# A change to a kernel

A Trainium2 kernel in raw Bass. Each change is traced through the code before it is run; then its result is given, and at the end why.

## The inputs

From the reference program:

~~~python
kernel_name = 'mk_gnn_ffn_d4_gnn_r16_22e692'
~~~

The reference program's inputs, by name, type and shape:

~~~text
x: float32 [3125, 256]
src: int32 [50000]
dst: int32 [50000]
edge_attr_256: float32 [50000, 256]
L0_gnn_W: float32 [256, 8, 32]
L0_gnn_att_src: float32 [8, 32]
L0_gnn_att_dst: float32 [8, 32]
L0_gnn_bias: float32 [256]
L0_ffn_gate_w: float32 [256, 16]
L0_ffn_gate_b: float32 [16]
L0_ffn_w1: float32 [16, 256, 512]
L0_ffn_b1: float32 [16, 512]
L0_ffn_w2: float32 [16, 512, 256]
L0_ffn_b2: float32 [16, 256]
L0_ffn_gamma: float32 [256]
L0_ffn_beta: float32 [256]
L1_gnn_W: float32 [8, 256, 32]
L1_gnn_a_src: float32 [8, 32]
L1_gnn_a_dst: float32 [8, 32]
L1_ffn_Wr: float32 [256, 8]
L1_ffn_br: float32 [8]
L1_ffn_W1: float32 [8, 256, 512]
L1_ffn_b1: float32 [8, 512]
L1_ffn_W2: float32 [8, 512, 256]
L1_ffn_b2: float32 [8, 256]
L1_ffn_gamma: float32 [256]
L1_ffn_beta: float32 [256]
L2_gnn_W1: float32 [256, 8, 32]
L2_gnn_a_src1: float32 [8, 32]
L2_gnn_a_dst1: float32 [8, 32]
L2_gnn_b1: float32 [256]
L2_gnn_W2: float32 [256, 1, 256]
L2_gnn_a_src2: float32 [1, 256]
L2_gnn_a_dst2: float32 [1, 256]
L2_gnn_b2: float32 [256]
L2_ffn_W_gat: float32 [256, 16]
L2_ffn_att_src: float32 [4, 4]
L2_ffn_att_dst: float32 [4, 4]
L2_ffn_b_gat: float32 [16]
L2_ffn_ln_gamma: float32 [16]
L2_ffn_ln_beta: float32 [16]
L2_ffn_W1: float32 [4, 256, 512]
L2_ffn_b1: float32 [4, 512]
L2_ffn_W2: float32 [4, 512, 256]
L2_ffn_b2: float32 [4, 256]
L2_ffn_edge_index: int32 [2, 65536]
L3_gnn_Wq: float32 [256, 256]
L3_gnn_bq: float32 [256]
L3_gnn_Wk: float32 [256, 256]
L3_gnn_bk: float32 [256]
L3_gnn_Wv: float32 [256, 256]
L3_gnn_bv: float32 [256]
L3_gnn_We: float32 [256, 256]
L3_gnn_Ws: float32 [256, 256]
L3_gnn_bs: float32 [256]
L3_ffn_Wr: float32 [256, 8]
L3_ffn_br: float32 [8]
L3_ffn_W1: float32 [8, 256, 256]
L3_ffn_b1: float32 [8, 256]
L3_ffn_g1: float32 [8, 256]
L3_ffn_be1: float32 [8, 256]
L3_ffn_m1: float32 [8, 256]
L3_ffn_v1: float32 [8, 256]
L3_ffn_W2: float32 [8, 256, 256]
L3_ffn_b2: float32 [8, 256]
L3_ffn_g2: float32 [8, 256]
L3_ffn_be2: float32 [8, 256]
L3_ffn_m2: float32 [8, 256]
L3_ffn_v2: float32 [8, 256]
L3_ffn_Wo: float32 [8, 256, 256]
L3_ffn_bo: float32 [8, 256]
~~~

## The kernel

This version passes the check below. Parts that the changes do not touch are left out, as marked.

~~~python
import math
from contextlib import ExitStack
import numpy as np
import concourse.bass as bass
from concourse import mybir
F32 = mybir.dt.float32
BF16 = mybir.dt.bfloat16
I32 = mybir.dt.int32
U32 = mybir.dt.uint32
ALU = mybir.AluOpType
ACT = mybir.ActivationFunctionType
AX = mybir.AxisListType
P = 128
N_NODES = 3125
D = 256
DC = D // P
NT = -(-N_NODES // P)
NPAD = NT * P
LAST = N_NODES - (NT - 1) * P
N_EDGES = 50000
HEADS = 8
C = D // HEADS
ROW = D + HEADS
STEPS = (N_EDGES + NT * (P - 1)) // P + 1
BATCH = 8
# ... lines 26 to 28 left out
RUNE = RUN * P
NB = STEPS // BATCH
# ... lines 31 to 36 left out
EPAD = (STEPS + NT + 2) * P
NEG = -1.0e30
UN = 5
assert NT % UN == 0
CK = 16
NCK = STEPS // CK
GR = 4
MOE_E = 16
MOE_R = 4
PIECES = 3
MOE_T = (2 * NPAD + MOE_E * (P - 1)) // P
HC = C + 1
HW = HEADS * HC
RW = HW + HEADS
MWL = HW + HEADS
assert STEPS % (2 * CK) == 0 and CK * HEADS == P and CK == 4 * GR
class Phase:
    def __init__(self, nc, name):
        self.nc, self.name, self.stack = nc, name, ExitStack()
# ... lines 56 to 60 left out
    def sb(self, name, shape, dt=F32):
        return self.stack.enter_context(self.nc.sbuf_tensor(f"{self.name}_{name}", shape, dt))
    def psum(self, name, shape, dt=F32):
        return self.stack.enter_context(self.nc.psum_tensor(f"{self.name}_{name}", shape, dt))
    def sem(self, name):
        return self.stack.enter_context(self.nc.semaphore(f"{self.name}_{name}"))
class Chain:
    def __init__(self, eng, sem):
        self.eng, self.sem, self.n = eng, sem, 0
    def link(self, ins):
        ins.then_inc(self.sem, 1)
        self.n += 1
        self.eng.wait_ge(self.sem, self.n)
    def note(self, ins):
        ins.then_inc(self.sem, 1)
        self.n += 1
    def settle(self):
        self.eng.wait_ge(self.sem, self.n)
# ... lines 79 to 81 left out
    nc.all_engine_barrier(sems_to_clear=range(min(given_back), max(given_back) + 1))
def bcast(ap, n):
# ... lines 84 to 93 stand in the diff
            @block.gpsimd
            def _(pool):
                nc.gpsimd.memset(K.ident[:], 0.0).then_inc(ident_zero, 1)
                pool.wait_ge(ident_zero, 1)
                nc.gpsimd.affine_select(out=K.ident[:], in_=K.ident[:], compare_op=ALU.not_equal, fill=1.0,
                                        base=0, pattern=[[-1, P]], channel_multiplier=1).then_inc(ident_set, 1)
                nc.gpsimd.iota(col_i[:], [[1, P]], base=0, channel_multiplier=0).then_inc(iota_set, 1)
                nc.gpsimd.iota(row_i[:], [[1, 1]], base=0, channel_multiplier=1).then_inc(iota_set, 1)
# ... lines 102 to 108 stand in the diff
                nc.vector.tensor_copy(K.row[:], row_i[:])
                dve.wait_ge(ident_set, 1)
# ... lines 111 to 140 stand in the diff
        nt_i = ph.sb("nt_i", [P, NT], I32)
        nt_s = ph.sb("nt_s", [P, NT], I32)
# ... lines 143 to 146 left out
        kio_i = ph.sb("kio_i", [KP, G4], I32)
        kio = ph.sb("kio", [KP, G4])
        passed = ph.sb("passed", [KP, G4, NT])
        part = ph.sb("part", [KP, G4, NT])
        blk = ph.sb("blk", [KP, G4])
        e0 = ph.sb("e0", [KP, G4])
        end = ph.sb("end", [KP, G4])
# ... lines 154 to 166 stand in the diff
        rel = ph.sb("rel", [KP, G4, P])
        rel1 = ph.sb("rel1", [KP, G4, P])
        rel_b = ph.sb("rel_b", [KP, G4, P], BF16)
        idc = ph.sb("idc", [KP, G4, P])
        bad = ph.sb("bad", [KP, G4, P])
        edge2 = ph.sb("edge2", [1, 2])
# ... lines 173 to 214 stand in the diff
                sp.dma_start(step_blk.rearrange("o (g p) -> p (o g)", p=KP), blk_i[:]).then_inc(stepd, 16)
                sp.dma_start(step_e0.rearrange("o (g p) -> p (o g)", p=KP), e0_i[:]).then_inc(stepd, 16)
                sp.wait_ge(stepd, 32)
                sp.dma_start(K.blk_row[:], step_blk).then_inc(row0, 16)
                sp.dma_start(K.e0_row[:], step_e0).then_inc(row0, 16)
                sp.wait_ge(row0, 32)
# ... lines 221 to 224 left out
                sp.dma_start(keys_d[0, 1:1 + STEPS * P].rearrange("(g p e) -> p g e", p=KP, e=P), kx[:, :, 0:P]).then_inc(keyw, 16)
                sp.dma_start(K.rel_rows.rearrange("(g p) e -> p g e", p=KP), rel_b[:]).then_inc(relw, 16)
                sp.wait_ge(endw, 64)
                sp.dma_start(kx[:, :, P:P + 1], ends_d[0:1, 1:STEPS + 1].rearrange("o (g p) -> p g o", p=KP)).then_inc(nextin, 16)
# ... lines 229 to 265 stand in the diff
                ch.link(nc.vector.tensor_scalar(nt_i[:], cnt[:], float(P - 1), None, ALU.add))
                ch.link(nc.vector.tensor_scalar(nt_s[:], nt_i[:], 7, None, ALU.arith_shift_right))
# ... lines 268 to 278 left out
                ch.link(nc.vector.tensor_reduce(tmp4[:], part[:, :, 0:NT - 1], AX.X, ALU.add))
                ch.note(nc.vector.tensor_scalar(end[:], tmp4[:], cnt[0:KP, 0:1], None, ALU.add))
# ... lines 281 to 312 stand in the diff
                ch.link(nc.vector.tensor_scalar(rel[:], rel1[:], 1.0, None, ALU.subtract))
                ch.note(nc.vector.tensor_scalar(kx[:, :, 0:P], rows[:, :, 1, :], 3.0, None, ALU.add))
                ch.note(nc.vector.tensor_copy(rel_b[:], rel[:]))
                ch.note(nc.vector.tensor_scalar(bad[:], valid[:], 1.0, -NEG, ALU.subtract, ALU.mult))
                ch.settle()
# ... lines 318 to 351 stand in the diff
                    if n:
                        pe.wait_ge(tab_copied, n)
                    if frm is last:
                        pe.wait_ge(lready, 1)
# ... lines 356 to 366 left out
def row_scales(nc, dve, ch, var_ready, std_ready, eps, stat, mean, rstd, a, b, turn=1):
# ... lines 368 to 380 left out
def norm_and_transpose(nc, K, name, y, xn, xnT, norm=True):
# ... lines 382 to 421 left out
        self.nc, self.y, self.xn, self.xnT, self.eps, self.groups, self.ident = nc, y, xn, xnT, eps, groups, ident
# ... lines 423 to 435 left out
        at = slice(ts[0], ts[-1] + 1)
# ... lines 437 to 443 left out
        at = slice(self.groups[g][0], self.groups[g][-1] + 1)
# ... lines 445 to 457 left out
class Kept:
    def __init__(self, nc, stack):
        def sb(name, shape, dt=F32):
            return stack.enter_context(nc.sbuf_tensor(name, shape, dt))
# ... lines 462 to 470 left out
        self.last_t = sb("last_t", [P, STEPS])
        self.src_t = sb("src_t", [P, TAB], U32)
# ... lines 473 to 480 stand in the diff
        self.of_tile = sb("of_tile", [P, CK])
        self.of_head = sb("of_head", [P, HEADS])
        self.head_of = sb("head_of", [HEADS, CK, HEADS])
        self.keys_d = nc.dram_tensor("keys", (1, STEPS * P + 2), F32, kind="Internal").ap()
        self.e_rows = nc.dram_tensor("e_rows", (STEPS * P, D), F32, kind="Internal").ap()
        self.rel_rows = nc.dram_tensor("rel_rows", (STEPS, P), BF16, kind="Internal").ap()
def norm_project(nc, K, name, y, xn, xnT, norm, w_view, att, att_heads, h_rows, adp, own):
    with Phase(nc, name) as ph:
# ... lines 489 to 493 left out
        rest = ph.sb("rest", [P, NT, HEADS])
# ... lines 495 to 500 left out
            def _(pool):
                nc.gpsimd.memset(h[:, :, 0:HW].rearrange("p t (h c) -> p t h c", c=HC)[:, :, :, C], 1.0).then_inc(ones_set, 1)
# ... lines 503 to 582 left out
    return sum(len(w_view(c)) for c in range(DC)) + 2
class EdgeTerms:
    PER_CHUNK = 4
    WALKS = 4
    TILES = -(-N_EDGES // P)
    def __init__(self, walk, edge_attr, we, rows):
        own = self.PER_CHUNK * (NCK - 2)
        self.attr, self.we, self.rows = edge_attr, we, rows
        head = 2 if walk < self.WALKS - 1 else 1
        assert (self.WALKS - 1) * (2 + own) + own + 1 == self.TILES
        base = walk * (2 + own)
        self.first = base + (2 if head == 2 else 0)
        start = base if head == 2 else self.TILES - 1
        self.head = (start * P, min((start + head) * P, N_EDGES))
# ... lines 597 to 603 stand in the diff
    SL, PER = 3, 6
    assert (NCK - 2) % PER == 0 and PER % SL == 0 and PER % 2 == 0
    with Phase(nc, name) as ph:
# ... lines 607 to 641 left out
        ea_in = [ph.sem(f"ea_in{m}") for m in range(2)]
# ... lines 643 to 648 stand in the diff
         inits_made, maxed, max_turned, x_made, p_made, scaled, hot_near, hot_built, msg_built, w_placed, summed, added, dv) = (
# ... lines 650 to 652 left out
        with nc.Block() as block:
            @block.gpsimd
            def _(pool):
                for c in range(NCK):
                    for g in range(NG4):
# ... lines 658 to 665 left out
                        for u in range(g * GR, (g + 1) * GR):
                            nc.gpsimd.indirect_dma_start(out=stage[:, c % SL, u, :], out_offset=None, in_=h_rows,
                                                         in_offset=bass.IndirectOffsetOnAxis(ap=K.src_t[:, c * CK + u:c * CK + u + 1], axis=0)).then_inc(gathered[c % SL], 16)
            @block.sync
            def _(sp):
# ... lines 671 to 674 left out
                def store(c):
                    sp.wait_ge(e_kept, 2 * c + 3)
                    if c < 0:
                        frm, to = head_view(e_s, part.rows[part.head[0]:part.head[1], :])
                    else:
                        frm, to = e_s[:, c % 2], part.rows[part.edges(c), :].rearrange("(u p) d -> p u d", p=P)
                    sp.dma_start(to, frm).then_inc(e_stored[c % 2], 16)
                for c in range(NCK):
# ... lines 683 to 685 left out
                    if c == 0:
                        sp.dma_start(we[:], part.we.rearrange("(c p) f -> p c f", p=P)).then_inc(we_in, 16)
                        to, frm = head_view(ea, part.attr[part.head[0]:part.head[1], :])
                        sp.dma_start(to, frm).then_inc(ea_in[1], 16)
                    if c < NTERM:
                        if c >= 1:
                            sp.wait_ge(ea_turned, 2 * c - 1)
                        sp.dma_start(ea[:, c % 2], part.attr[part.edges(c), :].rearrange("(u p) d -> p u d", p=P)).then_inc(ea_in[c % 2], 16)
                    if 1 <= c < 2:
# ... lines 695 to 704 stand in the diff
                STEP = SEG2 + 2 + 2 + 2
# ... lines 706 to 711 left out
                def logits(c, j, i):
                    m = i % 2
                    dve.wait_ge(expanded, c + 1)
                    nc.vector.tensor_reduce(ad[:], ps_ad[:].rearrange("p k j h -> p k h j"), AX.X, ALU.add).then_inc(dv, 1)
                    dve.wait_ge(gathered[i % SL], j * (PER // SL * 16 * CK) + (i // SL * 16 * CK + 16 * CK))
                    dve.wait_ge(dv, c * STEP + 1)
                    nc.vector.tensor_tensor(z[:], stage[:, i % SL, :, HW:RW], ad[:], ALU.add).then_inc(dv, 1)
# ... lines 719 to 725 stand in the diff
                    nc.vector.tensor_tensor_scan(local[:, 0, :][:, ::-1], cut_r, lgT[:, ::-1], NEG, ALU.add, ALU.max).then_inc(dv, 1)
# ... lines 727 to 729 left out
                    nc.vector.tensor_tensor(placed[:], cols.unsqueeze(1).to_broadcast([P, CK, 2]), bcast(K.of_tile[:], 2), ALU.mult).then_inc(ends_made, 1)
                    add(2)
                    add(3)
                def tile_tops(c, i, add):
# ... lines 734 to 745 left out
                                            ALU.mult).then_inc(tops_spread, 1)
# ... lines 747 to 753 stand in the diff
                    add(0)
                    dve.wait_ge(dv, c * STEP + SEG2 + 5)
                    nc.vector.tensor_tensor_scan(fwd[:], cut_f, lgT, init[:, 0:1], ALU.add, ALU.max).then_inc(dv, 1)
                    add(1)
                    dve.wait_ge(f_made, c + 1)
                    nc.vector.scalar_tensor_tensor(f_diag[:], K.ident[0:HEADS, 0:HEADS], f[:], K.ident[0:HEADS, 0:HEADS], ALU.mult, ALU.subtract).then_inc(diag_made, 1)
# ... lines 760 to 782 left out
                def adds(c, g, blks):
                    def add(u):
# ... lines 785 to 789 left out
                        to = acc[:, bass.ds(blks[t], 1), :].rearrange("p a d -> p (a d)")
                        nc.vector.tensor_tensor(to, to, ps_sum[u][:], ALU.add).then_inc(added, 1)
                    return add
                def chunk(c, j, i, after):
# ... lines 794 to 807 left out
                    if after >= 2:
                        nodes_hot(c + 2, j, i + 2)
                    for u in range(GR):
                        adds(c, GR - 1, blks)(u)
                nc.vector.memset(top[:], NEG).then_inc(cleared, 1)
                nc.vector.memset(acc[:], 0.0).then_inc(cleared, 1)
                dve.wait_ge(cleared, 2)
                dve.sem_inc(added, GR)
                nodes_hot(0, 0, 0)
                logits(0, 0, 0)
                for step in (tile_ends, tile_tops, edge_maxima):
# ... lines 819 to 824 stand in the diff
                chunk(NCK - 2, (NCK - 2) // PER, 0, 1)
# ... lines 826 to 987 left out
    _, ids = nc.values_load_multi_w_load_instructions(K.blk_row[0:1, bass.ds(c * CK, CK)], engines=(engine,), min_val=0, max_val=NT,
                                                            skip_runtime_bounds_check_because="edge_schedule counts the blocks that a step is past: 0 to NT whatever the edges are")
# ... lines 990 to 996 left out
        keys = ph.sb("keys", [P, RUNE + 2])
        seg = ph.sb("seg", [P, 2])
        cuts = [ph.sb(f"cut{d}", [1, P]) for d in range(2)]
# ... lines 1000 to 1008 left out
        packed, keyin, seg_made, seg_t, segw = (ph.sem(s) for s in ("packed", "keyin", "seg_made", "seg_t", "segw"))
# ... lines 1010 to 1015 left out
            def _(sp):
                for kk in range(KK):
                    sp.dma_start(keys[kk * HEADS:(kk + 1) * HEADS, :],
                                 over_partitions(K.keys_d[0, kk * RUNE:kk * RUNE + RUNE + 2], HEADS)).then_inc(keyin, 16)
# ... lines 1020 to 1047 left out
            def _(pool):
                for q, gs in enumerate(groups):
                    nc.gpsimd.tensor_copy(ft[:, gs[0] * P:(gs[-1] + 1) * P].rearrange("p (g k h) -> p g k h", k=KK, h=HEADS),
                                          by_run[:, gs[0]:gs[-1] + 1]).then_inc(packed, 1)
            @block.scalar
            def _(act):
                for q, gs in enumerate(groups):
                    act.wait_ge(turned, q + 1)
                    nc.scalar.copy(lt[:, gs[0] * P:(gs[-1] + 1) * P].rearrange("p (g e) -> p g e", e=P), ps[q % 2][:, 0:len(gs), :]).then_inc(lt_kept, 1)
                act.wait_ge(L_less, len(groups))
                nc.scalar.activation(L[:], L[:], ACT.Exp)
# ... lines 1059 to 1114 left out
        near, hot_built, weighed, far_weighed, w_placed, summed, zeroed, added = (
            ph.sem(s) for s in ("near", "hot_built", "weighed", "far_weighed", "w_placed", "summed", "zeroed", "added"))
# ... lines 1117 to 1119 left out
            def _(sp):
                for n in range(NB):
                    if n >= SLOTS:
                        sp.wait_ge(weighed, n - SLOTS + 1)
                        sp.wait_ge(far_weighed, n - SLOTS + 1)
                    sp.dma_start(stage[:, n % SLOTS], edge_rows[n * BATCH:(n + 1) * BATCH].rearrange("s p d -> p s d")).then_inc(gathered[n % SLOTS], 16)
# ... lines 1126 to 1187 left out
    acc = accs[0]
# ... lines 1189 to 1208 left out
            def _(pool):
                ch = Chain(pool, far)
                ts = FAR_TILES
                pool.wait_ge(inv_made, 1)
                ch.link(nc.gpsimd.tensor_tensor(by_head[:, ts], by_head[:, ts], bcast(r[:, ts, :], C), ALU.mult))
                ch.link(nc.gpsimd.tensor_tensor(K.x[:, ts, :], K.x[:, ts, :], acc[:, ts, 0:D], ALU.add))
def finish_gat(nc, K, name, acc, eps, bias, out, relu=False, add=True, own_rows=None, own=None):
# ... lines 1216 to 1231 left out
                def _(sp):
                    sp.dma_start(b[:], over_partitions(bias)).then_inc(bias_in, 16)
                    if own_rows is not None:
                        sp.dma_start(own_h[:], own_rows.rearrange("(t p) d -> p t d", p=P)[:, :, 0:HW]).then_inc(own_in, 16)
            if own_rows is not None:
                @block.scalar
                def _(act):
                    act.wait_ge(to_exp, 1)
                    nc.scalar.activation(share[:], share[:], ACT.Exp).then_inc(exp_made, 1)
# ... lines 1241 to 1300 left out
class Heads:
    def __init__(self, nc, ph, name, loops):
        self.rows = nc.dram_tensor(f"{name}_h_rows", (NPAD, RW), F32, kind="Internal").ap()
        self.adp = ph.sb(f"adp_{name}", [P, NT + 1, PIECES, HEADS], BF16)
        self.own = ph.sb(f"own_{name}", [P, NT, HEADS]) if loops else None
def gat_nodes(nc, K, name, heads, w_view, att, att_heads, src_x, norm=True):
    with Phase(nc, name + "_nodes") as nodes:
# ... lines 1308 to 1319 stand in the diff
        a, b = (Heads(nc, keep, name + s, True) for s in "ab")
        gat_nodes(nc, K, name + "a", a, w_views[0], atts[0], att_heads[0], K.x)
        with Phase(nc, name + "a_sums") as sums:
            acc = sums.sb("acc", [P, NT + 1, MWL])
# ... lines 1324 to 1327 left out
        acc = keep.sb("acc", [P, NT + 1, MWL])
# ... lines 1329 to 1331 left out
GN = GT * P
HALF = GN // 2
NG = NT // GT
# ... lines 1335 to 1341 left out
        w_in, made = ph.sem("w_in"), ph.sem("made")
        with nc.Block() as block:
            @block.sync
            def _(sp):
                sp.dma_start(w[:], wr.rearrange("(c p) e -> p c e", p=P)).then_inc(w_in, 16)
                sp.dma_start(b[:], over_partitions(br)).then_inc(w_in, 16)
# ... lines 1348 to 1360 left out
            def _(act):
                for t in range(NT):
                    for g, ts in enumerate(NORM_GROUPS):
                        if t == ts[0]:
                            nt.root(act, g)
                    nt.keep(act, t)
# ... lines 1367 to 1405 left out
            def _(act):
                act.wait_ge(gap_ready, 1)
                nc.scalar.activation(gap[:], gap[:], ACT.Exp).then_inc(exp_ready, 1)
# ... lines 1409 to 1423 left out
            def _(act):
                act.wait_ge(less, 1)
                nc.scalar.activation(lg[:], lg[:], ACT.Exp).then_inc(ex, 1)
# ... lines 1427 to 1439 left out
        w_in, dv, feat_ready, made, to_exp, ex, row_ready, spread = (
            ph.sem(n) for n in ("w_in", "dv", "feat_ready", "made", "to_exp", "ex", "row_ready", "spread"))
        with nc.Block() as block:
            @block.sync
            def _(sp):
                sp.dma_start(w[:], wr.rearrange("(c p) e -> p c e", p=P)).then_inc(w_in, 16)
                sp.dma_start(b[:], br.rearrange("(a e) -> a e", a=1)).then_inc(w_in, 16)
# ... lines 1447 to 1492 left out
            def _(act):
                for n in range(3):
                    act.wait_ge(to_exp, n + 1)
                    part = r[1][:] if n < 2 else r[1][:, 0:1]
                    nc.scalar.activation(part, part, ACT.Exp).then_inc(ex, 1)
class GatedRows:
    def __init__(self, nc, ph, gates, E, rows, acc, summed):
        self.nc, self.gates, self.E, self.rows, self.acc, self.summed = nc, gates, E, rows, acc, summed
        self.b = ph.sb("bias_rows", [P, E, D])
        self.b_in, self.laid = ph.sem("bias_in"), ph.sem("bias_laid")
# ... lines 1503 to 1516 left out
        b_in, turned, kept, made = (ph.sem(n) for n in ("b_in", "turned", "kept", "made"))
        with nc.Block() as block:
            @block.sync
            def _(sp):
                sp.dma_start(b[:], b2).then_inc(b_in, 16)
            @block.tensor
            def _(pe):
                nc.tensor.transpose(ps_g[:], gates[:, 0, :], K.ident[:]).then_inc(turned, 1)
                pe.wait_ge(b_in, 16)
                pe.wait_ge(kept, 1)
                nc.tensor.matmul(ps[:], gT[:], b[:], start=True, stop=True).then_inc(made, 1)
            @block.vector
            def _(dve):
                dve.wait_ge(turned, 1)
                nc.vector.tensor_copy(gT[:], ps_g[:]).then_inc(kept, 1)
                dve.wait_ge(made, 1)
                nc.vector.tensor_tensor(acc[:], acc[:], ps[:].unsqueeze(1).to_broadcast([P, NT, D]), ALU.add)
# ... lines 1534 to 1536 left out
def experts(nc, K, name, xnT, acc, gates, E, w1, b1, w2, func, F, picked=None, af=None, b2=None):
# ... lines 1538 to 1668 left out
        at = ph.sb("at", [P, NT, E])
# ... lines 1670 to 1676 left out
        base = ph.sb("base", [P, E])
# ... lines 1678 to 1680 left out
        last = ph.sb("last", [1, E])
# ... lines 1682 to 1743 left out
            def _(act):
                act.wait_ge(gap_ready, 1)
                nc.scalar.activation(gap[:], gap[:], ACT.Exp).then_inc(exp_ready, 1)
            @block.tensor
            def _(pe):
                pe.wait_ge(both_made, 1)
                nc.tensor.matmul(ps_within[:].rearrange("p t e -> p (t e)"), later[:], both[:].rearrange("p t e -> p (t e)"), start=True, stop=True)
                nc.tensor.matmul(ps_total[:].rearrange("p t e -> p (t e)"), K.ones[:], both[:].rearrange("p t e -> p (t e)"), start=True, stop=True).then_inc(counted, 1)
# ... lines 1752 to 1758 left out
        sent = [ph.sem(f"sent{g}") for g in range(NT // UN)]
        b_in, turned, kept, made, added = (ph.sem(n) for n in ("b_in", "turned", "kept", "made", "added"))
# ... lines 1761 to 1770 left out
            def _(sp):
                sp.dma_start(b[:], b2).then_inc(b_in, 16)
# ... lines 1773 to 1786 left out
            def _(act):
                for t in range(NT):
                    act.wait_ge(turned, t + 1)
                    nc.scalar.copy(gT[:, t, :], psg[t % 4][:]).then_inc(kept, 1)
            @block.vector
            def _(dve):
                for t in range(NT):
                    dve.wait_ge(sent[t // UN], 32 * UN)
                    dve.wait_ge(made, t + 1)
                    nc.vector.tensor_tensor(acc[:, t, :], acc[:, t, :], ps[t % 4][:], ALU.add).then_inc(added, 1)
# ... lines 1797 to 1814 left out
        x_in = [ph.sem(f"x_in{m}") for m in range(NB)]
# ... lines 1816 to 1949 left out
            def _(sp):
                af.load(sp)
# ... lines 1952 to 1974 left out
    def __init__(self, ph):
        self.expert = ph.sb("tile_expert", [1, MOE_T], I32)
        self.shelf = ph.sb("tile_shelf", [1, MOE_T], I32)
        self.need = ph.sb("tile_need", [1, MOE_T], I32)
        self.last = ph.sb("expert_last", [1, MOE_E], I32)
class Affine:
    def __init__(self, nc, ff, gamma, beta):
        self.nc, self.gamma, self.beta = nc, gamma, beta
        self.stat = ff.sb("stat", [P, NT, 6])
        self.gb = ff.sb("gb", [P, 2, D])
# ... lines 1985 to 2028 left out
            def _(act):
                act.wait_ge(var_ready, 1)
                nc.scalar.activation(b[:], a[:], ACT.Sqrt).then_inc(std_ready, 1)
                nc.scalar.copy(ps_g[:], gb[:, 0, :]).then_inc(placed, 1)
def edge_layer(nc, K, name, w, b):
    SCALE = 1.0 / math.sqrt(C)
    kv_rows = nc.dram_tensor(f"{name}_kv_rows", (NPAD, 2 * D), F32, kind="Internal").ap()
    val_rows = nc.dram_tensor(f"{name}_val_rows", (STEPS, P, D), F32, kind="Internal").ap()
# ... lines 2037 to 2057 left out
        w_in, made, kept, added = (ph.sem(s) for s in ("w_in", "made", "kept", "added"))
# ... lines 2059 to 2375 left out
    src_rows = nc.dram_tensor(f"{name}_src_rows", (NPAD, GV), F32, kind="Internal").ap()
# ... lines 2377 to 2398 left out
        w_in, w_ready, dv, made, top_ready, turned, diag_ready, spread, nb_ready, stored = (
            ph.sem(s) for s in ("w_in", "w_ready", "dv", "made", "top_ready", "turned", "diag_ready", "spread", "nb_ready", "stored"))
# ... lines 2401 to 2465 left out
        lo_rows = nc.dram_tensor(f"{name}_lo_rows", (GTILES, P), BF16, kind="Internal").ap()
# ... lines 2467 to 2485 left out
        wide = ph.sb("wide", [P, 2, GB, NT, GV])
# ... lines 2487 to 2491 left out
        e_in, dv, tables, lo_made, lo_turned, loT_made, lo_sent, ad_made, weighed, z_made, p_made, wide_made, summed, loops, total, zm = (
            ph.sem(s) for s in ("e_in", "dv", "tables", "lo_made", "lo_turned", "loT_made", "lo_sent", "ad_made", "weighed", "z_made", "p_made",
                                "wide_made", "summed", "loops", "total", "zm"))
# ... lines 2495 to 2661 left out
            def _(sp):
                for n, v in enumerate((b_gat, gamma, beta)):
                    sp.dma_start(vb[:, n], over_partitions(v)).then_inc(v_in, 16)
# ... lines 2665 to 2695 left out
            def _(act):
                act.wait_ge(var_ready, 1)
                nc.scalar.activation(std[:], var[:], ACT.Sqrt).then_inc(std_ready, 1)
        top2_gates(nc, K, name + "_top2", lg, 8, gates)
def gnn_moe_program(nc, I, out):
# ... lines 2701 to 2709 stand in the diff
            return lambda c: [(lambda to: to[:, 0:D].rearrange("p (h f) -> p h f", h=HEADS), w[:, c * P:(c + 1) * P, :].rearrange("h p f -> p h f"))]
        def flat(a):
            return a.rearrange("h f -> (h f)")
        def terms(walk):
            return EdgeTerms(walk, I["edge_attr_256"], I["L3_gnn_We"], K.e_rows)
        def feed_forward(name, body):
            with Phase(nc, name) as ff:
                acc = ff.sb("acc", [P, NT, D])
                xnT = ff.sb("xnT", [P, DC, NPAD])
# ... lines 2719 to 2725 stand in the diff
            norm_router(nc, K, "l0_route", K.x, acc, xnT, I["L0_ffn_gate_w"], I["L0_ffn_gate_b"], E, lg)
# ... lines 2727 to 2784 left out
~~~

## The check

Each version is built for the chip and then run in the instruction-level simulator with its race detector on. The run must end, and the outputs must be finite and agree with the reference within bounds. A version can fail by a data race, a semaphore race, a deadlock, NaN or inf, wrong values, a read of memory that it has not written, or a refusal by the build. The simulator fills memory that was never written with NaN and refuses most reads of bytes that still belong to an earlier tile.

## Change 1, to the kernel above

~~~diff
--- before.py
+++ after.py
@@ -84,10 +84,9 @@
     return ap.unsqueeze(len(ap.shape)).to_broadcast(list(ap.shape) + [n])
 def over_partitions(ap, n=P):
     return ap.partition_broadcast(n)
-def load_constants(nc, K, x_in):
+def load_constants(nc, K):
     with Phase(nc, "const") as ph:
         ident_zero, ident_set, iota_set = ph.sem("ident_zero"), ph.sem("ident_set"), ph.sem("iota_set")
-        x_zero, x_in_sem, conv = ph.sem("x_zero"), ph.sem("x_in"), ph.sem("conv")
         col_i = ph.sb("col_i", [P, P], I32)
         row_i = ph.sb("row_i", [P, 1], I32)
         with nc.Block() as block:
@@ -102,7 +101,7 @@
                 nc.gpsimd.memset(K.izero[:], 0).then_inc(ident_set, 1)
             @block.vector
             def _(dve):
-                nc.vector.memset(K.x[:, NT - 1, :], 0.0).then_inc(x_zero, 1)
+                nc.vector.memset(K.x[:, NT - 1, :], 0.0)
                 nc.vector.memset(K.ones[:], 1.0)
                 dve.wait_ge(iota_set, 2)
                 nc.vector.tensor_copy(K.col[:], col_i[:])
@@ -111,30 +110,23 @@
                 nc.vector.tensor_reduce(K.of_tile[:], K.ident[:].rearrange("p (k h) -> p k h", h=HEADS), AX.X, ALU.add)
                 nc.vector.tensor_reduce(K.of_head[:], K.ident[:].rearrange("p (k h) -> p h k", h=HEADS), AX.X, ALU.add)
                 nc.vector.tensor_copy(K.head_of[:], K.ident[0:HEADS, 0:HEADS].unsqueeze(1).to_broadcast([HEADS, CK, HEADS]))
-            @block.sync
-            def _(sp):
-                full = (NT - 1) * P
-                sp.dma_start(K.x[:, 0:NT - 1, :], x_in[0:full, :].rearrange("(t p) d -> p t d", p=P)).then_inc(x_in_sem, 16)
-                sp.wait_ge(x_zero, 1)
-                sp.dma_start(K.x[0:LAST, NT - 1, :], x_in[full:N_NODES, :]).then_inc(x_in_sem, 16)
-                sp.wait_ge(x_in_sem, 32)
-def edge_schedule(nc, K, src, dst, unused_rows):
+def edge_schedule(nc, K, x_in, src, dst):
     G4 = 4
     KP = STEPS // G4
     NCH, CH = 125, N_EDGES // 125
-    SHIFTS = 7
+    SPARE = 16
+    assert (EPAD - N_EDGES) % SPARE == 0
     with Phase(nc, "sched") as ph:
         pad_d = [nc.dram_tensor(f"{s}_pad", (EPAD // P, P), I32, kind="Internal").ap() for s in ("src", "dst")]
         step_blk = nc.dram_tensor("step_blk", (1, STEPS), I32, kind="Internal").ap()
         step_e0 = nc.dram_tensor("step_e0", (1, STEPS), I32, kind="Internal").ap()
         keys_d = K.keys_d
         ends_d = nc.dram_tensor("ends", (3, STEPS + 1), F32, kind="Internal").ap()
-        spare = ph.sb("spare", [2, 2, (EPAD - N_EDGES) // 2], I32)
+        cut_rows = nc.dram_tensor("cut_rows", (STEPS, 2 * P), BF16, kind="Internal").ap()
+        spare = ph.sb("spare", [SPARE, 2, (EPAD - N_EDGES) // SPARE], I32)
         d_i = ph.sb("d_i", [NCH, CH], I32)
         d_f = ph.sb("d_f", [NCH, CH])
-        thr_i = ph.sb("thr_i", [P, NT], I32)
-        thr = ph.sb("thr", [P, NT])
-        below = ph.sb("below", [NCH, NT, CH])
+        below = ph.sb("below", [NCH, 2, CH])
         cnt_part = ph.sb("cnt_part", [NCH, NT])
         off = ph.sb("off", [P, NT + 1])
         cnt = ph.sb("cnt", [P, NT])
@@ -154,13 +146,8 @@
         tmp4 = ph.sb("tmp4", [KP, G4])
         blk_i = ph.sb("blk_i", [KP, G4], I32)
         e0_i = ph.sb("e0_i", [KP, G4], I32)
-        line_i = ph.sb("line_i", [KP, G4], I32)
-        line = ph.sb("line", [KP, G4, 2], U32)
-        bit_i = ph.sb("bit_i", [KP, SHIFTS, G4], I32)
-        bit = ph.sb("bit", [KP, SHIFTS, G4])
-        lines_i = ph.sb("lines_i", [KP, G4, 2, 2, P], I32)
-        lines = [ph.sb(f"lines{n}", [KP, G4, 2, 2 * P]) for n in range(2)]
-        moved = ph.sb("moved", [KP, G4, 2, 2 * P])
+        first = ph.sb("first", [KP, G4], U32)
+        rows_i = ph.sb("rows_i", [KP, G4, 2, P], I32)
         rows = ph.sb("rows", [KP, G4, 2, P])
         ids = ph.sb("ids", [KP, G4, P])
         valid = ph.sb("valid", [KP, G4, P])
@@ -173,42 +160,44 @@
         kx = ph.sb("kx", [KP, G4, P + 1])
         last = ph.sb("last", [KP, G4, P])
         ends = ph.sb("ends", [HEADS, 2, STEPS + 1])
-        keys = ph.sb("keys", [P, NCK, P])
-        zeros = ph.sb("zeros", [P, MOE_T * D // 16])
+        cut = ph.sb("cut", [KP, G4, 2, P], BF16)
         ps_off = ph.psum("ps_off", [P, NT])
         ps_tab = ph.psum("ps_tab", [P, STEPS])
         pads, ld, made, dv, offs, rdy = (ph.sem(s) for s in ("pads", "ld", "made", "dv", "offs", "rdy"))
-        stepd, row0, rows_in, keyw, keyin = (ph.sem(s) for s in ("stepd", "row0", "rows_in", "keyw", "keyin"))
+        stepd, row0, rows_in, keyw, x_in_sem = (ph.sem(s) for s in ("stepd", "row0", "rows_in", "keyw", "x_in"))
+        cuts_made, cutw, cuts_in = (ph.sem(s) for s in ("cuts_made", "cutw", "cuts_in"))
         tab_done, tab_copied, kready, lready = (ph.sem(s) for s in ("tab_done", "tab_copied", "kready", "lready"))
         endw, endin, nextin = (ph.sem(s) for s in ("endw", "endin", "nextin"))
-        relw, zeros_set, zeroed = (ph.sem(s) for s in ("relw", "zeros_set", "zeroed"))
+        relw = ph.sem("relw")
+        def load_cuts(eng, ks):
+            eng.wait_ge(cutw, 16)
+            for k in ks:
+                eng.dma_start(K.cuts[k * HEADS:(k + 1) * HEADS].rearrange("h c a e -> h c (a e)"),
+                              over_partitions(cut_rows.rearrange("(c k) e -> k c e", k=CK)[k], HEADS)).then_inc(cuts_in, 16)
         with nc.Block() as block:
             @block.gpsimd
             def _(pool):
+                nc.gpsimd.iota(kio_i[:], [[KP, G4]], base=0, channel_multiplier=1).then_inc(made, 1)
+                nc.gpsimd.memset(edge2[:], -1.0).then_inc(made, 1)
                 nc.gpsimd.memset(spare[:, 0, :], 0)
                 nc.gpsimd.memset(spare[:, 1, :], -1).then_inc(made, 1)
-                nc.gpsimd.iota(thr_i[:], [[P, NT]], base=P, channel_multiplier=0).then_inc(made, 1)
-                nc.gpsimd.iota(kio_i[:], [[KP, G4]], base=0, channel_multiplier=1).then_inc(made, 1)
-                nc.gpsimd.memset(edge2[:], -1.0).then_inc(made, 1)
-                nc.gpsimd.memset(zeros[:], 0.0).then_inc(zeros_set, 1)
                 pool.wait_ge(pads, 64)
                 pool.wait_ge(rdy, 1)
                 for g in range(G4):
                     for a in range(2):
-                        for n in range(2):
-                            nc.gpsimd.indirect_dma_start(
-                                out=lines_i[:, g, a, n, :], out_offset=None, in_=pad_d[a],
-                                in_offset=bass.IndirectOffsetOnAxis(ap=line[:, g, n:n + 1], axis=0)).then_inc(rows_in, 16)
+                        nc.gpsimd.indirect_dma_start(
+                            out=rows_i[:, g, a, :], out_offset=None, in_=pad_d[a].rearrange("r (e o) -> (r e) o", o=1),
+                            in_offset=bass.IndirectOffsetOnAxis(ap=first[:, g:g + 1], axis=0)).then_inc(rows_in, 16)
             @block.sync
             def _(sp):
                 sp.dma_start(d_i[:], dst.rearrange("(p c) -> p c", c=CH)).then_inc(ld, 16)
                 for a, edges in enumerate((src, dst)):
                     flat = pad_d[a].rearrange("r e -> (r e)")
                     sp.dma_start(flat[0:N_EDGES], edges).then_inc(pads, 16)
-                sp.wait_ge(made, 4)
+                sp.wait_ge(made, 3)
                 for a in range(2):
                     flat = pad_d[a].rearrange("r e -> (r e)")
-                    sp.dma_start(flat[N_EDGES:EPAD].rearrange("(a n) -> a n", a=2), spare[:, a, :]).then_inc(pads, 16)
+                    sp.dma_start(flat[N_EDGES:EPAD].rearrange("(a n) -> a n", a=SPARE), spare[:, a, :]).then_inc(pads, 16)
                 sp.dma_start(keys_d[:, 0:1], edge2[:, 0:1]).then_inc(keyw, 16)
                 sp.dma_start(keys_d[:, STEPS * P + 1:STEPS * P + 2], edge2[:, 1:2]).then_inc(keyw, 16)
                 sp.wait_ge(rdy, 1)
@@ -229,37 +218,35 @@
                 sp.dma_start(ends[:, 0, 0:STEPS], over_partitions(ends_d[0, 0:STEPS], HEADS)).then_inc(endin, 16)
                 sp.dma_start(ends[:, 1, 1:STEPS + 1], over_partitions(ends_d[1, 0:STEPS], HEADS)).then_inc(endin, 16)
                 sp.dma_start(K.first_rel[:], over_partitions(ends_d[2, 0:STEPS].rearrange("(c k) -> k c", k=CK)[0], HEADS)).then_inc(endin, 16)
+                load_cuts(sp, range(0, CK, 2))
                 sp.wait_ge(keyw, 48)
-                for k in range(CK):
-                    sp.dma_start(keys[k * HEADS:(k + 1) * HEADS, :, :],
-                                 over_partitions(keys_d[0, 1:1 + STEPS * P].rearrange("(c k e) -> k c e", k=CK, e=P)[k], HEADS)).then_inc(keyin, 16)
                 sp.wait_ge(relw, 16)
                 sp.wait_ge(endin, 48)
+                sp.wait_ge(cuts_in, 16 * CK)
             @block.scalar
             def _(act):
-                act.wait_ge(zeros_set, 1)
-                for n in range(16):
-                    act.dma_start(unused_rows.rearrange("r d -> (r d)").rearrange("(n p q) -> n p q", n=16, p=P)[n], zeros[:]).then_inc(zeroed, 16)
-                rest = K.e_rows[N_EDGES:STEPS * P, :].rearrange("r d -> (r d)")
-                wide = MOE_T * D // 16
-                whole, over = divmod((STEPS * P - N_EDGES) * D // P, wide)
-                for n in range(whole):
-                    act.dma_start(rest[n * P * wide:(n + 1) * P * wide].rearrange("(p q) -> p q", p=P), zeros[:]).then_inc(zeroed, 16)
-                act.dma_start(rest[whole * P * wide:].rearrange("(p q) -> p q", p=P), zeros[:, 0:over]).then_inc(zeroed, 16)
-                act.wait_ge(zeroed, 16 * (16 + whole + 1))
+                full = (NT - 1) * P
+                act.dma_start(K.x[:, 0:NT - 1, :], x_in[0:full, :].rearrange("(t p) d -> p t d", p=P)).then_inc(x_in_sem, 16)
+                act.dma_start(K.x[0:LAST, NT - 1, :], x_in[full:N_NODES, :]).then_inc(x_in_sem, 16)
+                act.wait_ge(cuts_made, 1)
+                act.dma_start(cut_rows.rearrange("(g p) e -> p g e", p=KP), cut[:].rearrange("p g a e -> p g (a e)")).then_inc(cutw, 16)
+                load_cuts(act, range(1, CK, 2))
+                act.wait_ge(x_in_sem, 32)
             @block.vector
             def _(dve):
                 ch = Chain(dve, dv)
-                dve.wait_ge(made, 4)
-                ch.note(nc.vector.tensor_copy(thr[:], thr_i[:]))
-                ch.note(nc.vector.tensor_copy(kio[:], kio_i[:]))
                 ch.note(nc.vector.memset(one25[:], 1.0))
                 ch.note(nc.vector.memset(off[:, 0:1], 0.0))
+                ch.note(nc.vector.memset(cut[:, :, :, 0], 0.0))
+                dve.wait_ge(made, 1)
+                ch.note(nc.vector.tensor_copy(kio[:], kio_i[:]))
                 dve.wait_ge(ld, 16)
                 ch.link(nc.vector.tensor_copy(d_f[:], d_i[:]))
-                ch.link(nc.vector.tensor_tensor(below[:], d_f[:].unsqueeze(1).to_broadcast([NCH, NT, CH]),
-                                                bcast(thr[0:NCH, :], CH), ALU.is_lt))
-                nc.vector.tensor_reduce(cnt_part[:], below[:], AX.X, ALU.add).then_inc(offs, 1)
+                for t in range(NT):
+                    if t >= 2:
+                        dve.wait_ge(offs, t - 1)
+                    nc.vector.tensor_scalar(below[:, t % 2, :], d_f[:], float(P * (t + 1)), 0.0, ALU.is_lt, ALU.add,
+                                            accum_out=cnt_part[:, t:t + 1]).then_inc(offs, 1)
                 dve.wait_ge(tab_done, 1)
                 ch.link(nc.vector.tensor_copy(off[:, 1:NT + 1], ps_off[:]))
                 ch.link(nc.vector.tensor_tensor(cnt[:], off[:, 1:NT + 1], off[:, 0:NT], ALU.subtract))
@@ -281,32 +268,14 @@
                 ch.settle()
                 ch.note(nc.vector.tensor_copy(blk_i[:], blk[:]))
                 ch.link(nc.vector.tensor_copy(e0_i[:], e0[:]))
-                ch.link(nc.vector.tensor_scalar(line_i[:], e0_i[:], 7, None, ALU.arith_shift_right))
-                ch.note(nc.vector.tensor_copy(line[:, :, 0], line_i[:]))
-                ch.link(nc.vector.tensor_scalar(line[:, :, 1], line_i[:], 1.0, None, ALU.add))
+                ch.link(nc.vector.tensor_copy(first[:], e0_i[:]))
                 dve.sem_inc(rdy, 1)
-                for n in range(SHIFTS):
-                    ch.note(nc.vector.tensor_scalar(bit_i[:, n, :], e0_i[:], n, 1, ALU.arith_shift_right, ALU.bitwise_and))
-                ch.settle()
-                ch.note(nc.vector.tensor_copy(bit[:], bit_i[:]))
-                dve.wait_ge(rows_in, 16 * 4 * G4)
-                ch.link(nc.vector.tensor_copy(lines[0][:].rearrange("p g a (n e) -> p g a n e", e=P), lines_i[:]))
-                width = 2 * P
-                for n in reversed(range(SHIFTS)):
-                    was, now = lines[n % 2], lines[(n + 1) % 2]
-                    width -= 1 << n
-                    for g in range(G4):
-                        ch.note(nc.vector.tensor_tensor(moved[:, g, :, 0:width], was[:, g, :, (1 << n):(1 << n) + width], was[:, g, :, 0:width], ALU.subtract))
-                    ch.settle()
-                    for g in range(G4):
-                        ch.note(nc.vector.scalar_tensor_tensor(now[:, g, :, 0:width], moved[:, g, :, 0:width], bit[:, n, g:g + 1],
-                                                               was[:, g, :, 0:width], ALU.mult, ALU.add))
-                    ch.settle()
-                ch.link(nc.vector.tensor_copy(rows[:], lines[1][:, :, :, 0:P]))
                 ch.link(nc.vector.tensor_tensor(ids[:], K.col[0:KP, :].unsqueeze(1).to_broadcast([KP, G4, P]), bcast(e0[:], P), ALU.add))
                 ch.note(nc.vector.tensor_scalar(idc[:], ids[:], float(N_EDGES - 1), None, ALU.min))
                 ch.note(nc.vector.tensor_tensor(valid[:], ids[:], bcast(end[:], P), ALU.is_lt))
                 ch.note(nc.vector.tensor_scalar(tmp4[:], blk[:], -float(P), 1.0, ALU.mult, ALU.add))
+                dve.wait_ge(rows_in, 16 * 2 * G4)
+                ch.note(nc.vector.tensor_copy(rows[:], rows_i[:]))
                 ch.settle()
                 ch.link(nc.vector.tensor_tensor(rel[:], rows[:, :, 1, :], bcast(tmp4[:], P), ALU.add))
                 ch.link(nc.vector.tensor_tensor(rel1[:], rel[:], valid[:], ALU.mult))
@@ -318,34 +287,34 @@
                 ch.link(nc.vector.tensor_tensor(kx[:, :, 0:P], kx[:, :, 0:P], valid[:], ALU.mult))
                 ch.link(nc.vector.tensor_scalar(kx[:, :, 0:P], kx[:, :, 0:P], 3.0, None, ALU.subtract))
                 dve.sem_inc(kready, 1)
+                ch.link(nc.vector.tensor_tensor(rel1[:, :, 1:P], kx[:, :, 1:P], kx[:, :, 0:P - 1], ALU.not_equal))
+                ch.note(nc.vector.tensor_scalar(cut[:, :, 0, 1:P], rel1[:, :, 1:P], NEG, None, ALU.mult))
+                ch.note(nc.vector.tensor_scalar(cut[:, :, 1, 1:P], rel1[:, :, ::-1][:, :, 0:P - 1], NEG, None, ALU.mult))
+                ch.settle()
+                dve.sem_inc(cuts_made, 1)
                 ch.note(nc.vector.memset(K.src_t[:, STEPS:TAB], 0))
                 ch.note(nc.vector.memset(K.id_t[:, STEPS:TAB], 0))
                 ch.note(nc.vector.memset(ends[:, 1, 0:1], -2.0))
-                ch.note(nc.vector.memset(K.cuts_f[:, :, 0], 0.0))
-                ch.note(nc.vector.memset(K.cuts_r[:, :, 0], 0.0))
                 ch.note(nc.vector.memset(K.links_r[:, :, 0], 0.0))
-                dve.wait_ge(nextin, 16)
-                nc.vector.tensor_tensor(last[:], kx[:, :, 0:P], kx[:, :, 1:P + 1], ALU.not_equal).then_inc(lready, 1)
                 for n, to in enumerate((K.rel_t, K.bad_t, K.src_t, K.id_t, K.last_t)):
+                    if to is K.last_t:
+                        dve.wait_ge(nextin, 16)
+                        nc.vector.tensor_tensor(last[:], kx[:, :, 0:P], kx[:, :, 1:P + 1], ALU.not_equal).then_inc(lready, 1)
                     dve.wait_ge(tab_done, 2 + n)
                     nc.vector.tensor_copy(to[:, 0:STEPS], ps_tab[:]).then_inc(tab_copied, 1)
                 dve.wait_ge(tab_copied, 1)
                 ch.note(nc.vector.tensor_scalar(K.nrel_t[:], K.rel_t[:], -1.0, None, ALU.mult))
                 dve.wait_ge(endin, 48)
                 by_k = K.links_f[:].rearrange("h c (k j) -> h c k j", j=2)
-                first = ends[:, 0, 0:STEPS].rearrange("h (c k) -> h c k", k=CK)
-                ch.note(nc.vector.tensor_tensor(by_k[:, :, :, 0], first, ends[:, 1, 0:STEPS].rearrange("h (c k) -> h c k", k=CK), ALU.not_equal))
-                ch.note(nc.vector.tensor_tensor(by_k[:, :, :, 1], first, ends[:, 1, 1:STEPS + 1].rearrange("h (c k) -> h c k", k=CK), ALU.not_equal))
+                head = ends[:, 0, 0:STEPS].rearrange("h (c k) -> h c k", k=CK)
+                ch.note(nc.vector.tensor_tensor(by_k[:, :, :, 0], head, ends[:, 1, 0:STEPS].rearrange("h (c k) -> h c k", k=CK), ALU.not_equal))
+                ch.note(nc.vector.tensor_tensor(by_k[:, :, :, 1], head, ends[:, 1, 1:STEPS + 1].rearrange("h (c k) -> h c k", k=CK), ALU.not_equal))
                 ch.settle()
                 ch.link(nc.vector.tensor_scalar(K.links_f[:], K.links_f[:], NEG, None, ALU.mult))
-                ch.note(nc.vector.tensor_copy(K.links_r[:, :, 1:2 * CK], K.links_f[:, :, ::-1][:, :, 0:2 * CK - 1]))
-                dve.wait_ge(keyin, 16 * CK)
-                ch.link(nc.vector.tensor_tensor(K.cuts_f[:, :, 1:P], keys[:, :, 1:P], keys[:, :, 0:P - 1], ALU.not_equal))
-                ch.link(nc.vector.tensor_scalar(K.cuts_f[:, :, 1:P], K.cuts_f[:, :, 1:P], NEG, None, ALU.mult))
-                nc.vector.tensor_copy(K.cuts_r[:, :, 1:P], K.cuts_f[:, :, ::-1][:, :, 0:P - 1])
+                nc.vector.tensor_copy(K.links_r[:, :, 1:2 * CK], K.links_f[:, :, ::-1][:, :, 0:2 * CK - 1])
             @block.tensor
             def _(pe):
-                pe.wait_ge(offs, 1)
+                pe.wait_ge(offs, NT)
                 nc.tensor.matmul(ps_off[:], K.ones[0:NCH, :], cnt_part[:], start=True, stop=True).then_inc(tab_done, 1)
                 pe.wait_ge(kready, 1)
                 for n, frm in enumerate((rel, bad, None, idc, last)):
@@ -473,8 +442,7 @@
         self.id_t = sb("id_t", [P, TAB], U32)
         self.blk_row = sb("blk_row", [1, STEPS], I32)
         self.e0_row = sb("e0_row", [1, STEPS], I32)
-        self.cuts_f = sb("cuts_f", [P, NCK, P], BF16)
-        self.cuts_r = sb("cuts_r", [P, NCK, P], BF16)
+        self.cuts = sb("cuts", [P, NCK, 2, P], BF16)
         self.links_f = sb("links_f", [HEADS, NCK, 2 * CK])
         self.links_r = sb("links_r", [HEADS, NCK, 2 * CK])
         self.first_rel = sb("first_rel", [HEADS, NCK])
@@ -597,7 +565,32 @@
     def edges(self, c):
         start = (self.first + c * self.PER_CHUNK) * P
         return slice(start, start + self.PER_CHUNK * P)
-def gat_edges(nc, K, name, h_rows, adp, acc, loops, part):
+class ZeroRows:
+    PIECES = 16
+    WIDE = MOE_T * D // PIECES
+    def __init__(self, nc, ph, unused_rows, rest_rows):
+        self.nc = nc
+        self.zeros = ph.sb("zeros", [P, self.WIDE])
+        self.set, self.sent = ph.sem("zeros_set"), ph.sem("zeros_sent")
+        self.unused = unused_rows.rearrange("r d -> (r d)").rearrange("(n p q) -> n p q", n=self.PIECES, p=P)
+        self.rest = rest_rows.rearrange("r d -> (r d)")
+        self.whole, self.over = divmod(self.rest.shape[0] // P, self.WIDE)
+        self.count = self.PIECES + self.whole + 1
+        assert 0 < self.over
+    def clear(self, dve):
+        self.nc.vector.memset(self.zeros[:], 0.0).then_inc(self.set, 1)
+    def send(self, sp, n):
+        if n == 0:
+            sp.wait_ge(self.set, 1)
+        if n < self.PIECES:
+            sp.dma_start(self.unused[n], self.zeros[:]).then_inc(self.sent, 16)
+        elif n < self.count:
+            at = (n - self.PIECES) * P * self.WIDE
+            wide = self.WIDE if n < self.count - 1 else self.over
+            sp.dma_start(self.rest[at:at + P * wide].rearrange("(p q) -> p q", p=P), self.zeros[:, 0:wide]).then_inc(self.sent, 16)
+    def settle(self, sp):
+        sp.wait_ge(self.sent, 16 * self.count)
+def gat_edges(nc, K, name, h_rows, adp, acc, loops, part, unused=None):
     MW = HW + (HEADS if loops else 0)
     NG4 = CK // GR
     SUM0 = 16
@@ -643,6 +636,8 @@
         e_stored = [ph.sem(f"e_stored{m}") for m in range(2)]
         lgT, maxT, ps_ends = ps_w[:, 0:P], ps_w[:, P:2 * P], ps_w[0:HEADS, 2 * P:2 * P + 2 * CK]
         ps_init, ps_f = ps_w[:, 2 * P + 2 * CK:2 * P + 2 * CK + 2], ps_w[:, 2 * P + 2 * CK + 2:]
+        zr = None if unused is None else ZeroRows(nc, ph, unused, K.e_rows[N_EDGES:STEPS * P, :])
+        assert zr is None or zr.count <= NCK
         rel_in = [ph.sem(f"rel_in{m}") for m in range(2)]
         gathered = [ph.sem(f"gathered{m}") for m in range(SL)]
         (cleared, hotT_built, expanded, lg_made, lg_turned, ends_made, ends_placed, topc_made, tops_spread, f_made, diag_made, f_placed,
@@ -695,10 +690,14 @@
                         store(-1)
                     if 3 <= c < NTERM + 3:
                         store(c - 3)
+                    if zr is not None:
+                        zr.send(sp, c)
                 for c in range(NCK - 3, NTERM):
                     store(c)
                 for m in range(2):
                     sp.wait_ge(e_stored[m], 16 * (NTERM // 2 + 1))
+                if zr is not None:
+                    zr.settle(sp)
             @block.vector
             def _(dve):
                 SEG2 = 2
@@ -719,7 +718,7 @@
                     dve.wait_ge(dv, c * STEP + 2)
                     nc.vector.scalar_tensor_tensor(lg[:, m], z[:], 0.2, z[:], ALU.mult, ALU.max).then_inc(lg_made, 1)
                 def tile_ends(c, i, add):
-                    cut_f, cut_r = (cut[:, bass.ds(c, 1), :].rearrange("p c e -> p (c e)") for cut in (K.cuts_f, K.cuts_r))
+                    cut_f, cut_r = (K.cuts[:, bass.ds(c, 1), a, :].rearrange("p c e -> p (c e)") for a in range(2))
                     dve.wait_ge(lg_turned, c + 1)
                     nc.vector.tensor_tensor_scan(local[:, 1, :], cut_f, lgT, NEG, ALU.add, ALU.max).then_inc(dv, 1)
                     add(0)
@@ -747,7 +746,7 @@
                     for u in range(1, GR):
                         add(u)
                 def edge_maxima(c, i, add):
-                    cut_f, cut_r = (cut[:, bass.ds(c, 1), :].rearrange("p c e -> p (c e)") for cut in (K.cuts_f, K.cuts_r))
+                    cut_f, cut_r = (K.cuts[:, bass.ds(c, 1), a, :].rearrange("p c e -> p (c e)") for a in range(2))
                     nc.vector.tensor_scalar(first_hot[:], K.col[0:HEADS, :], K.first_rel[:, bass.ds(c, 1)], None, ALU.is_equal)
                     dve.wait_ge(inits_made, c + 1)
                     nc.vector.tensor_copy(init[:], ps_init).then_inc(dv, 1)
@@ -819,6 +818,8 @@
                     step(0, 0, lambda u: None)
                 nodes_hot(1, 0, 1)
                 exponents(0, 0)
+                if zr is not None:
+                    zr.clear(dve)
                 with dve.Fori(0, (NCK - 2) // PER) as j:
                     for i in range(PER):
                         chunk(j * PER + i, j, i, 2)
@@ -1308,12 +1309,12 @@
         xnT = nodes.sb("xnT", [P, DC, NPAD])
         xn = nodes.sb("xn", [P, NT, D]) if norm else src_x
         norm_project(nc, K, name + "_proj", src_x, xn, xnT, norm, w_view, att, att_heads, heads.rows, heads.adp, heads.own)
-def gat_layer(nc, K, name, w_view, att, att_heads, eps, bias, part, relu=False):
+def gat_layer(nc, K, name, w_view, att, att_heads, eps, bias, part, relu=False, unused=None):
     with Phase(nc, name + "_attn") as keep:
         heads = Heads(nc, keep, name, False)
         gat_nodes(nc, K, name, heads, w_view, att, att_heads, K.x)
         acc = keep.sb("acc", [P, NT + 1, HW])
-        gat_edges(nc, K, name + "_edges", heads.rows, heads.adp, acc, False, part)
+        gat_edges(nc, K, name + "_edges", heads.rows, heads.adp, acc, False, part, unused)
         finish_gat(nc, K, name + "_fin", acc, eps, bias, K.x, relu)
 def gat_pair(nc, K, name, w_views, atts, att_heads, eps, biases, parts):
     with Phase(nc, name + "_attn") as keep:
@@ -2701,9 +2702,9 @@
     with ExitStack() as stack:
         stack.enter_context(nc.allow_non_contiguous_dma(reason="small tables and transposed vectors"))
         K = Kept(nc, stack)
-        load_constants(nc, K, I["x"])
+        load_constants(nc, K)
         pair_rows, out_rows = (nc.dram_tensor(n, (MOE_T * P, D), F32, kind="Internal").ap() for n in ("pair_rows", "out_rows"))
-        edge_schedule(nc, K, I["src"], I["dst"], pair_rows)
+        edge_schedule(nc, K, I["x"], I["src"], I["dst"])
         def rows_view(w):
             return lambda c: [(lambda to: to[:, 0:D], w[c * P:(c + 1) * P].rearrange("p h f -> p (h f)"))]
         def heads_view(w):
@@ -2719,7 +2720,7 @@
                 body(ff, acc, xnT)
         clear_semaphores(nc)
         gat_layer(nc, K, "l0", rows_view(I["L0_gnn_W"]), [flat(I["L0_gnn_att_src"]), flat(I["L0_gnn_att_dst"])], HEADS, 1e-16,
-                  I["L0_gnn_bias"], terms(0), relu=True)
+                  I["L0_gnn_bias"], terms(0), relu=True, unused=pair_rows)
         def l0(ff, acc, xnT):
             E = 16
             g, lg = ff.sb("g", [P, NT, E]), ff.sb("lg", [P, NT, E])
~~~

### Trace

1. The hunks in order.
- load_constants: loses `x_in`, three semaphores and the sync block; the memset of `K.x[:, NT - 1, :]` no longer increments.
- edge_schedule buffers: `spare` becomes [16, 2, n]; `below` [NCH, 2, CH]; `thr`, `line`, `bit`, `lines`, `moved`, `keys` and `zeros` go; `first`, `rows_i`, `cut` and DRAM `cut_rows` come.
- Pool and sync: one gather per (g, a) at element offsets; `made` counts to 3; `load_cuts` runs on two queues.
- Scalar: loads `K.x`, stores `cut`, loads odd k.
- Vector: counts by `accum_out`; cuts are made from `kx`; `last` moves into the table loop.
- Kept: `K.cuts` replaces `cuts_f` and `cuts_r`.
- gat_edges: `ZeroRows`, with sync sending one piece per chunk and Vector clearing `zeros` before the loop.
- Call sites: `unused=pair_rows` for l0 only.

2. Constants: NT = 25, LAST = 53, STEPS = 53175 // 128 + 1 = 416, KP = 104, NCK = 26, EPAD = 443 * 128 = 56704. EPAD - N_EDGES = 6704 = 16 * 419, so the new assert holds.

3. Is the `K.x` memset ordered with the scalar queue's load of rows 0 to 52 of tile 24? No semaphore joins them now. The block ends in between, however. `nc.vector.tensor_copy(K.head_of[:], ...)` and Vector's other constants also leave that block without an increment and are used by later phases. In the old version `K.x` itself reached the next users only through the end of the block after `sp.wait_ge(x_in_sem, 32)`. The scalar queue now ends with `act.wait_ge(x_in_sem, 32)`. Block ends thus carry the order.

4. `made`: Pool increments in the order iota, `edge2`, second `spare` memset. Vector waits for 1 and reads only `kio_i`; sync waits for 3 before reading `spare` and `edge2`. The increments come from one engine in sequence, so value 1 means the iota.

5. Counts: trip t writes `below[:, t % 2, :]`. At t = 2 the wait is offs >= 1, which is trip 0, the last user of slot 0; at t = 24 it is offs >= 23, trip 22. PE waits for 25 before the matmul on `cnt_part`. Threshold 128(t + 1) matches the old iota with base P and step P. Second op add with 0.0 gives a sum along the free dimension. `cnt_part` is fp32, so the counts are exact.

6. Gather: `first` is linked before `rdy`, and Pool waits for `rdy` and pads >= 64. Eight gathers give 128, matching `16 * 2 * G4`. Each index has step one element and the destination takes 128. An offset near 53200 plus 128 stays below 56704. The Trainium skill does not say how the builder sizes a gather from a [56704, 1] view, so nothing is rested on it.

7. Cuts: `rel1` was last read by the linked `rel` subtraction, so overwriting it is ordered. Forward entry e is kx[e] != kx[e - 1]; the reverse entries 1 to 127 take forward 127 to 1, as before. Column 0 is memset at the start. Scalar waits for `cuts_made`, stores, and both queues wait for cutw >= 16. Row s = c * 16 + k lands on partitions 8k to 8k + 7. Sync waits for 256 = 16 * CK at the end, which covers both queues.

8. `kx` column 128 arrives by DMA while Vector reads columns 0 to 127 for the cuts: disjoint bytes. `last` reads column 128 after `nextin`. In the table loop at n = 4, Vector has already raised `tab_copied` to 4, so PE can arrive at its `lready` wait; no cycle. The removed `keyin` wait had only `keys` as its reader, which is gone. `first` as a view is renamed `head`, so the buffer is not shadowed.

9. ZeroRows sizes: MOE_T = 8432 // 128 = 65, WIDE = 65 * 256 / 16 = 1040 (4160 B). The rest is 3248 * 256 / 128 = 6496 = 6 * 1040 + 256, so count = 23 <= 26 and over = 256. The last range ends exactly at the array's end. Space: gat_pair's attention keeps two `adp`, two `own` and a wider `acc`, about 3.7 KB more than l0, so 4160 B in l0 alone is close to an already accepted load. No complete total can be formed.

10. Does the `set` wait close a cycle? Sync at c = 0 runs the loads of chunk 0, then `zr.send(sp, 0)`, which does `sp.wait_ge(self.set, 1)`. Sync can issue nothing for c = 1 until Vector has run `zr.clear(dve)`. Vector's order ahead of the clear is `nodes_hot(0, 0, 0)`, `logits`, three steps, `nodes_hot(1, 0, 1)`, `exponents(0, 0)`, then the clear. So the question is whether `nodes_hot(1, 0, 1)` needs something that sync issues in trip 1.

11. Its body and lines 683 to 685 are left out. What is printed: `rel_in` has two semaphores, `K.rel_rows` is a per-step row table in DRAM, and `nodes_hot` takes (c, j, i), the form that `logits` uses to compute a DMA count inside the loop. `PER % 2 == 0` is asserted, as a two-slot count needs. Sync's loop opens each trip with three omitted lines before `if c == 0`; weights, attributes and stores of that loop are printed, leaving the relative rows as its natural per-chunk load. On that layout chunk 1's rows are issued at c = 1 into slot 1.

12. Run by hand: sync c = 0 loads rows 0, weights and attributes, then waits for `set` >= 1 (value 0). Vector passes chunk 0 and arrives at `nodes_hot(1, 0, 1)`, needing `rel_in[1]` >= 16 (value 0). Its only increment lies in sync's trip 1. Vector would raise `set` only afterwards. Neither moves. In the old version sync went on to c = 1 at once. A load issued one chunk ahead, or from another queue, would dissolve this; that cannot be excluded from the printed lines.

13. The remainder of ZeroRows: `settle` waits for 16 * 23 = 368, matching 23 sends. `pair_rows` is filled before l0's feed-forward. The `e_rows` tail begins at row 50000, past every `part.rows` slice, so no write overlaps.

14. Forecast: the schedule rewrite closes throughout. The riskiest new wait is `sp.wait_ge(self.set, 1)` in trip 0, set against a clear placed behind `nodes_hot(1, 0, 1)`. If that step takes its rows from sync's second trip, the hang occurs on every schedule, in the first layer. A hang is the likelier result, with the hidden lines as the remaining doubt.

Verdict before the run: it deadlocks (chance of passing: 36 in 100).

### Result

The version deadlocked.

~~~text
DeadlockException: Deadlock detected!
simulate(): machine quiescent with 6 timeline(s) still parked — deadlock:
  Core 0: DVE waits for SP, SP waits for DVE.
  The program has branches, so an instruction said to be still to come may never run.
  Core 0: DVE is stuck at I-2507 (EventSemaphore, just before kernel.py:710): l0_edges_rel_in1 (Sem151) is 0 and must be >= 16. SP I-2300 (DMACopy, kernel.py:680) would add 16, but comes 1 instruction after I-2299, where SP is stuck; 12 more instructions would add to it.
  Core 0: SP is stuck at I-2299 (DMACopy, kernel.py:586): l0_edges_zeros_set (Sem148) is 0 and must be >= 1. DVE I-2511 (Memset, kernel.py:581) would add 1, but comes 3 instructions after I-2507, where DVE is stuck.
  Core 0: PL is stuck at I-1029 (RegisterMove, just before kernel.py:662): l0_edges_msg_built (Sem175) is 0 and must be >= 1. DVE I-2527 (TensorTensor, kernel.py:774) would add 1, but comes 8 instructions after I-2507, where DVE is stuck; 31 more instructions would add to it.
  Core 0: ACT is stuck at I-4941 (Activation, kernel.py:848): l0_edges_x_made (Sem170) is 0 and must be >= 1. DVE I-2510 (TensorTensor, kernel.py:769) would add 1, but comes 2 instructions after I-2507, where DVE is stuck; 7 more instructions would add to it.
  Core 0: PE is stuck at I-5535 (EventSemaphore, just before kernel.py:913): l0_edges_hotT_built (Sem156) is 1 and must be >= 2. DVE I-2508 (TensorScalarPtr, kernel.py:710) would add 1, but comes 1 instruction after I-2507, where DVE is stuck; 6 more instructions would add to it.
~~~

## Trying a fix

Steps 10 to 12 found it: DVE waits for `l0_edges_rel_in1` >= 16, SP for `l0_edges_zeros_set` >= 1, and each supplier follows the other's wait. `zr.clear(dve)` must precede every Vector wait that needs sync's second trip; before `nodes_hot(0, 0, 0)` it does.

~~~diff
--- before.py
+++ after.py
@@ -813,4 +813,6 @@
                 dve.wait_ge(cleared, 2)
                 dve.sem_inc(added, GR)
+                if zr is not None:
+                    zr.clear(dve)
                 nodes_hot(0, 0, 0)
                 logits(0, 0, 0)
@@ -819,6 +821,4 @@
                 nodes_hot(1, 0, 1)
                 exponents(0, 0)
-                if zr is not None:
-                    zr.clear(dve)
                 with dve.Fori(0, (NCK - 2) // PER) as j:
                     for i in range(PER):
~~~

Vector then clears `zeros` after only its own two memsets, so `set` reaches 1 without anything from sync, and sync goes on to the rows for slot 1. Nothing else reads or writes `zeros` before the sends, and no buffer or count changes. The remaining risk is a fault hidden behind the hang: a wrong value from the new cuts or counts, or a race of the zero stores in lines left out. The printed counts close, so passing is likely. Chance of passing: 88 in 100.

The patched version passed the check.

The run confirms that the early clear breaks the cycle and that no further fault shows in the simulator; the patched version was not run on a chip. The patch cures the fault and keeps the whole change. It gives up starting Vector's chunk 0 ahead of the memset of `zeros`. A call just before `nodes_hot(1, 0, 1)` would also precede the parked wait.

## Why change 1 failed

An engine's stream does not pass an unmet wait, so two engines hang when each keeps, behind its own unmet wait, the increment that the other's wait needs. The rule comes from the code and the message. Before the change Pool filled `zeros` and the scalar queue waited for it in `edge_schedule`, so sync's chunk loop had no such wait. A chip would hang too: both waits are ordinary semaphore waits on in-order streams, and the Trainium skill's page "Debugging Trainium Hangs" names an unsatisfiable set of semaphore waits as a usual cause. Not run on a chip.

The trace in hindsight. The forecast of a deadlock was right, and steps 10 to 12 decided it. They rested partly on left-out lines: step 11 inferred from the two `rel_in` semaphores that chunk 1's rows are issued in sync's trip c = 1. The message bears that out, with a DMA of sync one instruction behind the parked one.

Step 12's "Its only increment lies in sync's trip 1" is false: besides SP I-2300 the message counts 12 more instructions that would add to `rel_in1`. I-2300 is the next of them, and the hang stands all the same.

The patched version's pass settles the doubt left in step 6, about the gather, for the simulator only. The one in step 9, about the space, is settled by the build.

To carry over. When a semaphore wait is added to an engine's stream, check that the instruction raising it does not stand behind a wait that can be met, directly or through other engines, only by what the first engine issues after the added wait.
